# A change to a kernel

A Trainium2 kernel in raw Bass. Each change is traced through the code before it is run; then its result is given, and at the end why.

## The inputs

From the reference program:

~~~python
kernel_name = 'mk_adaln_d1_jaxref_r8_7fcaa9'
~~~

The reference program's inputs, by name, type and shape:

~~~text
L0_attn_x: float32 [8, 256, 256]
L0_attn_W_qkv: float32 [8192, 256]
L0_attn_W_z: float32 [4096, 256]
L0_attn_W_b: float32 [32, 256]
L0_attn_W_a: float32 [32, 256]
L0_attn_conv_w: float32 [8192, 4]
L0_attn_dt_bias: float32 [32]
L0_attn_A_log: float32 [32]
L0_attn_norm_w: float32 [128]
L0_attn_W_out: float32 [256, 4096]
L0_ffn_w_gate: float32 [256, 1024]
L0_ffn_w_up: float32 [256, 1024]
L0_ffn_w_down: float32 [1024, 256]
L0_c: float32 [8, 256]
L0_wmod: float32 [256, 1536]
~~~

## The kernel

This version passes the check below. Parts that the changes do not touch are left out, as marked.

~~~python
from collections import namedtuple
from contextlib import ExitStack
import concourse.bass as bass
from concourse import mybir
ALU = mybir.AluOpType
ACT = mybir.ActivationFunctionType
AXX = mybir.AxisListType.X
F32 = mybir.dt.float32
F16 = mybir.dt.float16
P = 128
HP = P // 2
B, T, C = 8, 256, 256
NK, PV = 16, 2
NV = NK * PV
TAPS = 4
FF = 1024
CK = C // P
BG = 2
NB = B // BG
CH = T // P
TL = BG * CH
TOK = BG * T
U = TL * PV
NT = B * CH
STEPS = NK * NB
# ... lines 26 to 31 stand in the diff
W_SCALE = 64.0
Y_SCALE = P ** 0.5 / (2.0 * W_SCALE * W_SCALE)
BETA, EG, NEGP, BSUF, KINDS = 0, 1, 2, 3, 4
QCOLS, ZCOL, OCOL, WCOLS = 512, 1024, 1536, 2048
Step = namedtuple("Step", "hp i")
def adaln_deltanet_ffn(nc, x, wh, nw, wba, dtb, alog, wgate, wup, wdown, cT, wmod, out):
    with ExitStack() as ctx:
        def sb(name, shape, dt=F32):
            return ctx.enter_context(nc.sbuf_tensor(name, shape, dt))
        S = {}
        def sig(name):
            if name not in S:
                S[name] = ctx.enter_context(nc.semaphore(name))
            return S[name]
        def need(eng, name, count):
            if isinstance(count, int) and count <= 0:
                return
            eng.wait_ge(sig(name), count)
        bank = [ctx.enter_context(nc.psum_tensor(f"bank{i}", [P, 512], F32)) for i in range(8)]
        bP, bB, bS, bL = bank[0:2], bank[2:4], bank[4:6], bank[6:8]
        ident = sb("ident", [P, P])
# ... lines 53 to 61 left out
        mhalf = sb("mhalf", [P, 16])
        eps = sb("eps", [P, 16])
# ... lines 64 to 66 left out
        modT = sb("modT", [P, CK * 6, B])
        h16 = sb("h16", [P, 2, CK, NB, TOK], F16)
        cols = sb("cols", [P, KINDS, NT, NV])
        g_cols = sb("g_cols", [P, 2, NT, NV], F16)
        y_acc = sb("y_acc", [P, NT, C])
        w_raw = sb("w_raw", [P, WCOLS + 4 * TAPS])
        w16 = sb("w16", [P, 2, 2, WCOLS], F16)
# ... lines 74 to 76 left out
        cc = sb("cc", [P, 4, TOK])
        n2 = sb("n2", [P, 4, 2, TL])
        n2m = sb("n2m", [P, 4, 2, TL])
        sq = sb("sq", [P, 2, TL, P])
        rn = sb("rn", [P, TL])
        kn = sb("kn", [P, 2, TL, P])
        knT = sb("knT", [P, 2, TL, P])
        qT = sb("qT", [P, 2, BG, P])
        v = sb("v", [P, 2, TL, PV, P])
        g_le = sb("g_le", [P, 2, U, P], F16)
        ae = sb("ae", [P, 2, U, P])
        at, e_raw = ae[:, 0], ae[:, 1]
        e_b = sb("e_b", [P, U, P + 1])
        pt = sb("pt", [P, 2, U, P])
# ... lines 91 to 95 left out
        yl = sb("yl", [P, NL, U, P], F16)
        hm = sb("hm", [P, U, P], F16)
        tt = sb("tt", [P, U, P])
        sol = sb("sol", [P, 6, BG * PV * P])
        us, u0, st, rr, u1, qs = (sol[:, i] for i in range(6))
        o = sb("o", [P, TL, PV, P])
        osq = sb("osq", [P, U, P])
        oss = sb("oss", [P, TL, PV])
        osc = sb("osc", [P, 2, TL, PV])
        zth = sb("zth", [P, TL, PV * P])
# ... lines 106 to 111 stand in the diff
                for b_ in (o[:].rearrange("p t v d -> p (t v d)"), flat(osq[:]), flat(zth[:]), flat(zg[:]))]
        xn = [flat(b_[:]).rearrange("p (t c) -> p t c", c=C) for b_ in (go, tt)]
        hT = y_acc[:].rearrange("p (b t) c -> p b (t c)", b=NB).rearrange("p b (k t) -> p b k t", k=CK)
        ba = sol[:, 0:2].rearrange("p i n -> p (i n)").rearrange("p (t h) -> p t h", h=2 * NV)
        ba_exp, ba_neg, ba_one, ba_dt = (sol[:, i].rearrange("p (t h) -> p t h", h=NV) for i in range(2, 6))
# ... lines 117 to 133 left out
        mod_rows = v[0:B].rearrange("p r t v d -> p (r t v d)")[:, 0:6 * C]
        gate_raw = mod_rows.rearrange("p (h i c) -> p h i c", h=2, i=3)[:, :, 2, :]
        gate_rows, g_sign = (kn[0:B, i].rearrange("p t s -> p (t s)").rearrange("p (h c) -> p h c", h=2) for i in range(2))
        g_abs = qT[0:B].rearrange("p r g s -> p (r g s)").rearrange("p (h c) -> p h c", h=2)
# ... lines 138 to 161 stand in the diff
            return s.hp * LOOP + s.i
        def head(s):
            return s.hp * 2 + s.i // NB
# ... lines 165 to 172 left out
        def lags(hp, i, most):
            found = []
            for lag in range(most + 1):
                n = None if not isinstance(hp, int) else hp * LOOP + i - lag
# ... lines 177 to 190 stand in the diff
            return ap.rearrange("p (b h s) -> p b h s", h=2, s=LEVELS[l])[:, :, 1, :]
        def lefts(ap, l):
# ... lines 193 to 197 left out
        def grid(bk):
            return bk[:].rearrange("p (u s) -> p u s", s=P)
        block = ctx.enter_context(nc.Block())
        @block.sync
        def _(sp):
            sp.dma_start(cT_sb, cT).then_inc(sig("cond_dma"), 16)
            sp.dma_start(x_in[0], x_t[0]).then_inc(sig("x_dma_0"), 16)
# ... lines 205 to 209 left out
            sp.dma_start(rows[:, 0:NV], dtb).then_inc(sig("setup_dma"), 16)
            sp.dma_start(rows[:, NV:2 * NV], alog).then_inc(sig("setup_dma"), 16)
            sp.dma_start(nw_sb[:], nw).then_inc(sig("setup_dma"), 16)
            sp.dma_start(w_raw[:], wh[0]).then_inc(sig("w_dma"), 16)
            sp.wait_ge(sig("gate_rows"), 5)
            sp.dma_start(gate_store, gate_rows.rearrange("p h c -> p (h c)")).then_inc(sig("gate_dma"), 16)
            def load_weights(head, count):
# ... lines 217 to 219 left out
                sp.dma_start(w_raw[:], src).then_inc(sig("w_dma"), 16)
            load_weights(1, 1)
            with sp.Fori(2, NK) as head:
# ... lines 223 to 255 stand in the diff
        def _(pool):
            gp = nc.gpsimd
            cst = sig("pool_const")
            gp.memset(ones[:], 1.0).then_inc(cst, 1)
            gp.memset(mhalf[:], -0.5).then_inc(cst, 1)
            gp.memset(eps[:], EPS_LN).then_inc(cst, 1)
            gp.memset(twoI[:], 2.0).then_inc(cst, 1)
            gp.memset(neg16[:], 0.0).then_inc(cst, 1)
            gp.memset(blockrows, 1.0).then_inc(cst, 1)
# ... lines 265 to 290 left out
                gp.tensor_tensor(ve[:, ts], mv[:, ts, 1], eps[:, 0:TL], ALU.add).then_inc(sig("ln_eps"), 1)
                pool.wait_ge(sig("ln_eps"), b + 1)
                gp.tensor_tensor(rstd[:, ts], ve[:, ts], mhalf[:, 0:TL], ALU.pow).then_inc(sig("ln_rstd"), 1)
# ... lines 294 to 341 left out
            def output_scale(s):
# ... lines 343 to 350 left out
                gp.tensor_tensor(osc[:, 1].rearrange("p t v -> p (t v)"), osc[:, 0].rearrange("p t v -> p (t v)"),
                                 mhalf[:, 0:U], ALU.pow).then_inc(sig("osc"), 1)
            def scaled_output(s):
# ... lines 354 to 357 left out
                gp.tensor_tensor(go[:], osq[:],
                                 osc[:, 1].rearrange("p t v -> p (t v)").unsqueeze(2).broadcast_to([P, U, P]),
                                 ALU.mult).then_inc(sig("go"), 1)
            def first_inverse(s):
                n = N(s)
                need(pool, "a1", n + 1)
# ... lines 364 to 369 stand in the diff
                if s1:
                    low_half(s1)
                if s3:
                    output_scale(s3)
                    scaled_output(s3)
                if s1:
                    first_inverse(s1)
                if s0:
# ... lines 378 to 389 stand in the diff
            def m(o_, l_, r_, start=True, stop=True):
                return mm(o_, l_, r_, start=start, stop=stop, skip_group_check=True)
            def tr(o_, i_, id_):
                return nc.tensor.transpose(o_, i_, id_)
# ... lines 394 to 409 left out
            for k in range(CK):
                for i in range(6):
                    c_ = i * C + k * P
# ... lines 413 to 445 left out
            def split_product(out_, left_, right_):
                steps = [(l_[a], r_[b]) for l_, r_ in zip(left_, right_) for a, b in ((0, 0), (0, 1), (1, 0))]
                for n_, (l_, r_) in enumerate(steps):
                    ins = m(out_, l_, r_, start=(n_ == 0), stop=(n_ == len(steps) - 1))
                return ins
# ... lines 451 to 469 left out
            def turn_output(h, s):
                need(pe, "go", N(s) + 1)
                for u in range(4 * h, 4 * h + 4):
                    ins = tr(bP[h][:, (u % 4) * P:(u % 4) * P + P], go[:, u], ident[:])
                ins.then_inc(sig("gt_ps"), 1)
# ... lines 475 to 576 left out
            def state(s):
                need(pe, "us", N(s) * 4 + 4)
                for g in range(BG):
                    ins = m(bS[1][:, g * C:g * C + C], kn[:, ring(s), 2 * g], us[:, g * C:g * C + C])
                ins.then_inc(sig("s_ps"), 1)
# ... lines 582 to 588 left out
            def key_state(s):
                need(pe, "st", N(s) + 1)
                for g in range(BG):
                    ins = m(bS[1][:, g * C:g * C + C], knT[:, ring(s), 2 * g + 1], st[:, g * C:g * C + C])
                ins.then_inc(sig("ks_ps"), 1)
            def query_state(s):
                need(pe, "o0", N(s) + 1)
                need(pe, "qk", N(s) + 1)
                for g in range(BG):
                    ins = m(bS[0][:, g * C:g * C + C], qT[:, ring(s), g], st[:, g * C:g * C + C])
                ins.then_inc(sig("qs_ps"), 1)
# ... lines 600 to 623 left out
            def bank_turn_output(h, s0, s3):
                if s0:
                    need(pe, f"conv{2 + h}", N(s0) * 3 + 3)
                else:
                    need(pe, "zg", min((N(s3) + 1) * 2 + h + 1, STEPS * 2 - 1 + h))
                    need(pe, "ya", (N(s3) - 1) * 2 + h + 1)
# ... lines 630 to 642 left out
            def body(s0, s1, s2, s3):
# ... lines 644 to 731 left out
                if s1:
# ... lines 733 to 735 left out
                    level_left(3, s1)
                    bank_z(1, s0, s3)
# ... lines 738 to 788 stand in the diff
            act.wait_ge(sig("cond_dma"), 48)
            A(c_th, cT_sb, ACT.Tanh, scale=0.5).then_inc(sig("silu_c"), 1)
            for n_ in range(3):
                act.wait_ge(sig("mod_ps"), n_ + 1)
                A(mod_rows[:, n_ * 512:n_ * 512 + 512], bank[3 + n_][0:B, :], ACT.Copy).then_inc(sig("mod_copied"), 1)
            act.wait_ge(sig("rows_ps"), 1)
            A(expA, bank[2][:, NV:2 * NV], ACT.Exp).then_inc(sig("rows_ready"), 1)
            A(dtb_b, bank[2][:, 0:NV], ACT.Copy).then_inc(sig("rows_ready"), 1)
            act.wait_ge(sig("modT_ready"), 1)
            for b in range(NB):
                for k in range(CK):
                    act.wait_ge(sig("xnT_ps"), b * CK + k + 1)
                    for g in range(BG):
                        s_ = b * BG + g
                        A(hT[:, b, k, g * T:g * T + T], bank[k][:, g * T:g * T + T], ACT.Identity,
                          scale=modT[:, k * 6 + 1, s_:s_ + 1], bias=modT[:, k * 6, s_:s_ + 1]).then_inc(sig("hT"), 1)
# ... lines 805 to 807 left out
            for q in range(4):
                A(w16[:, 0, 0, q * 512:q * 512 + 512], w_raw[:, q * 512:q * 512 + 512], ACT.Copy,
                  scale=W_SCALE).then_inc(sig("w_hi"), 1)
# ... lines 811 to 885 left out
            def inverse_left(l, s):
                need(act, "left_ps", N(s) * NL + l + 1)
                A(lefts(inv[:, ring(s)], l), halves(bL[0], l), ACT.Copy).then_inc(sig("x_ready"), 1)
            def inverse_right(l, s):
                need(act, "right_ps", N(s) * NL + l + 1)
                A(rights(invT[:, ring(s)], l), halves(bL[1], l), ACT.Copy).then_inc(sig("xt_ready"), 1)
            def refined(s):
                n = N(s)
                need(act, "u1_ps", n)
                for h in range(2):
                    need(act, "tm_ps", n * 2 + h + 1)
                    A(tt[:, 4 * h:4 * h + 4], grid(bS[h]), ACT.Copy).then_inc(sig("tt"), 1)
# ... lines 898 to 908 left out
            def state_kept(s):
                n = N(s)
                need(act, "s_ps", n + 1)
                need(act, "qs_ps", n)
                A(st, bS[1][:], ACT.Copy).then_inc(sig("st"), 1)
            def first_output(s):
                n = N(s)
                need(act, "o0_ps", n + 1)
                need(act, "zo", n)
                A(o[:].rearrange("p (g c) v d -> p g c (v d)", c=CH)[:, :, 0, :],
                  bS[0][:].rearrange("p (g n) -> p g n", g=BG), ACT.Copy).then_inc(sig("o0"), 1)
# ... lines 920 to 928 left out
            def second_kept(s):
                n = N(s)
                need(act, "u1_ps", n + 1)
                need(act, "o1_ps", n)
                A(u1, bS[1][:], ACT.Copy).then_inc(sig("u1"), 1)
# ... lines 934 to 946 left out
            def output_high(h, s):
                n = N(s)
                need(act, "gt_ps", n * 2 + h + 1)
                need(act, "y_ps", (n - 1) * 2 + h + 1)
                A(goT16[:, 0, 4 * h:4 * h + 4], grid(bP[h]), ACT.Copy, scale=nw_sb[:, 0:1]).then_inc(sig("gh"), 1)
            def body(s0, s1, s2, s3):
# ... lines 953 to 1009 left out
                if s1:
                    z_tanh(0, s1)
                    inverse_left(3, s1)
                if s0:
                    high_half(s0)
# ... lines 1015 to 1047 stand in the diff
            def silu_condition():
                dve.wait_ge(sig("silu_c"), 1)
                V.tensor_scalar(c_th, c_th, 1.0, 0.5, ALU.add, ALU.mult).then_inc(sig("silu_c"), 1)
                dve.wait_ge(sig("silu_c"), 2)
                V.tensor_tensor(silu_c, c_th, cT_sb, ALU.mult).then_inc(sig("silu_c"), 1)
            def layernorm_stats(b):
                dve.wait_ge(sig(f"x_dma_{b}"), 16)
                for t in range(TL):
                    V.bn_stats(stats[:, b * TL + t, :], x_in[b][:, t, :]).then_inc(sig("ln_stats"), 1)
                dve.wait_ge(sig("ln_stats"), (b + 1) * TL)
                for t in range(TL):
                    V.bn_aggr(mv[:, b * TL + t, :], stats[:, b * TL + t, :]).then_inc(sig("ln_aggr"), 1)
# ... lines 1060 to 1174 left out
                V.tensor_reduce(n2[:, blk(s), i], sq[:, i], AXX, ALU.add).then_inc(sig("n2"), 1)
# ... lines 1176 to 1264 left out
            def output_sums(s):
                n = N(s)
                need(dve, "osq", n + 1)
                need(dve, "osc", (n - 1) * 2 + 1)
                V.tensor_reduce(oss[:].rearrange("p t v -> p (t v)"), osq[:], AXX, ALU.add).then_inc(sig("oss"), 1)
# ... lines 1270 to 1276 left out
            def output_low(h, s):
                n = N(s)
                need(dve, "gh", n * 2 + h + 1)
                V.scalar_tensor_tensor(goT16[:, 1, 4 * h:4 * h + 4], grid(bP[h]), nw_sb[:, 0:1],
                                       goT16[:, 0, 4 * h:4 * h + 4], ALU.mult, ALU.subtract).then_inc(sig("gw"), 1)
# ... lines 1282 to 1286 left out
                    V.tensor_copy(dst, bP[h][:]).then_inc(sig("ya"), 1)
                else:
                    need(dve, "ya", (n - NB) * 2 + h + 1)
                    V.tensor_tensor(dst, dst, bP[h][:], ALU.add).then_inc(sig("ya"), 1)
            def body(s0, s1, s2, s3):
# ... lines 1292 to 1345 left out
                if s1:
                    z_gate(0, s1)
                    level_rows(4, s1)
                if s0:
# ... lines 1350 to 1436 stand in the diff
    import concourse.bacc as bacc
    from concourse.bass_utils import run_bass_kernel_spmd
    a = {k.replace("L0_", ""): np.asarray(v) for k, v in inputs.items()}
    qd = NK * P
# ... lines 1441 to 1446 left out
    for h in range(NK):
        vs = slice(h * PV * P, (h + 1) * PV * P)
        q, k, vv = wq[h * P:(h + 1) * P], wq[qd + h * P:qd + (h + 1) * P], wq[2 * qd:][vs]
# ... lines 1450 to 1475 left out
~~~

## The check

Each version is built for the chip and then run in the instruction-level simulator with its race detector on. The run must end, and the outputs must be finite and agree with the reference within bounds. A version can fail by a data race, a semaphore race, a deadlock, NaN or inf, wrong values, a read of memory that it has not written, or a refusal by the build. The simulator fills memory that was never written with NaN and refuses most reads of bytes that still belong to an earlier tile. The race detector takes semaphore waits and drains, with what follows from them, as order. Queue order serves between TensorE's matmuls and transposes, except in the row-tile case below; on another engine it does not order a compute instruction's write after an earlier compute instruction's read, whatever the distance. It also counts as data races, when nothing orders them, two engines on one PSUM bank and 32-partition quadrant, reads included; two matmuls from different row tiles of one tiling mode into one bank and quadrant; and two Pool instructions in which different Q7 cores both read or both write the same 16 partitions, the cores being counted from each operand's start partition. A wait on an engine's compute instruction covers its earlier compute instructions. Most reads of SBUF or PSUM bytes last written under another tensor's name are refused, padding included.

## Change 1, to the kernel above

~~~diff
--- before.py
+++ after.py
@@ -26,6 +26,9 @@
 LOOP = 2 * NB
 LEVELS = (2, 4, 8, 16, 32, 64)
 NL = len(LEVELS)
+PLANES = 4
+UNITS = NT
+HEADROOM = TL + 1
 NEG = -30000.0
 EPS_LN, EPS_RMS, EPS_K2 = 1e-5, 1e-6, 1e-24
 GUARD = 0.25
@@ -106,6 +109,7 @@
         zg = sb("zg", [P, TL, PV * P])
         go = sb("go", [P, U, P])
         goT16 = sb("goT16", [P, 2, U, P], F16)
+        f_small = sb("f_small", [P, 2 * TL * 10])
         def flat(ap):
             return ap.rearrange("p u s -> p (u s)")
         x_in = [b_.rearrange("p (t c) -> p t c", c=C)
@@ -138,24 +142,30 @@
         blockrows = yl[:, :, 0, :]
         same = hm
         gate_store = nc.dram_tensor("gate_store", (B, 2 * C), F32, kind="Internal").ap()
-        wg_sb = w_raw[:, 0:WCOLS].rearrange("p (k n) -> p k n", k=CK)
-        wu_sb = cc[:].rearrange("p i t -> p (i t)").rearrange("p (k n) -> p k n", k=CK)
+        wg_raw = w_raw[:, 0:WCOLS]
+        cc_flat = cc[:].rearrange("p i t -> p (i t)")
+        wu_raw = cc_flat
         wd_sb = ae[:].rearrange("p i u s -> p (i u s)").rearrange("p (f c) -> p f c", c=C)
-        gates = pt[:].rearrange("p r u s -> p (r u s)").rearrange("p (g h c) -> p g h c", g=4, h=2)
+        wg_parts = [w16[:, 0, a].rearrange("p (k n) -> p k n", k=CK) for a in range(2)]
+        wu_flat = [g_le[:].rearrange("p r u s -> p (r u s)"), yl[:, 0:2].rearrange("p l u s -> p (l u s)")]
+        wu_parts = [w_.rearrange("p (k n) -> p k n", k=CK) for w_ in wu_flat]
+        gates_a = pt[:].rearrange("p r u s -> p (r u s)").rearrange("p (g c) -> p g c", c=C)
+        gates_f = sol[:, 0:4].rearrange("p i n -> p (i n)").rearrange("p (g c) -> p g c", c=C)
         x_f = [v[:, i].rearrange("p t v d -> p (t v d)").rearrange("p (t c) -> p t c", c=C) for i in range(2)]
-        xn_f = flat(tt[:]).rearrange("p (t c) -> p t c", c=C)
-        h_ffn = [sol[:, 2 * i:2 * i + 2] for i in range(2)]
-        f_th, f_a, f_h, f_s = flat(osq[:]), flat(go[:]), flat(zth[:]), flat(zg[:])
-        f_sT = o[:].rearrange("p t v d -> p (t v) d")
-        f_adj = yl[:, 0].rearrange("p u s -> p (u s)").rearrange("p (i n) -> p i n", i=4)
-        f_part = yl[:, 1].rearrange("p u s -> p (u s)").rearrange("p (i n) -> p i n", i=4)
-        f_keep = yl[:, 2].rearrange("p u s -> p (u s)").rearrange("p (i n) -> p i n", i=4)
-        f_two = flat(yl[:, 3])[:, 0:512].rearrange("p (i n) -> p i n", i=2)
+        xn_f = w_raw[:, 0:WCOLS].rearrange("p (t c) -> p t c", c=C)
+        h_f = sq[:].rearrange("p r t s -> p (r t s)").rearrange("p (t k s) -> p t k s", k=CK, s=P)
+        f_rank_in, f_th = cc_flat[:, 0:1024], cc_flat[:, 1024:2048]
+        f_gate, f_up = flat(tt[:]), knT[:].rearrange("p r t s -> p (r t s)")
+        f_h = [kn[:].rearrange("p r t s -> p (r t s)"), flat(e_b[:])[:, 0:1024]]
+        f_s = [o[:].rearrange("p t v d -> p (t v d)"), flat(osq[:]), flat(zth[:]), flat(zg[:])]
+        f_adj, f_part, f_keep = (yl[:, i].rearrange("p u s -> p (u s)").rearrange("p (i n) -> p i n", i=PLANES)
+                                 for i in (2, 3, 4))
+        f_two = flat(yl[:, 5])[:, 0:512].rearrange("p (i n) -> p i n", i=2)
         yo = [sol[:, 4][:, 0:C], sol[:, 4][:, C:2 * C]]
-        f_stats = sol[:, 5][:, 0:6 * TL].rearrange("p (t s) -> p t s", s=6)
-        f_mv = sol[:, 5][:, 32:32 + 2 * TL].rearrange("p (t s) -> p t s", s=2)
-        f_ve = sol[:, 5][:, 48:48 + TL]
-        f_rstd = sol[:, 5][:, 64:64 + TL]
+        f_stats = f_small[:, 0:6 * 8].rearrange("p (t s) -> p t s", s=6)
+        f_mv = f_small[:, 48:64].rearrange("p (t s) -> p t s", s=2)
+        f_ve = f_small[:, 64:72]
+        f_rstd = f_small[:, 72:80]
         x_t = x.rearrange("(n t p) c -> n p t c", p=P, t=TL)
         out_t = out.rearrange("(n p) c -> n p c", p=P)
         def N(s):
@@ -177,14 +187,16 @@
                 found.append(Step(hp, i - lag) if n is None or 0 <= n < STEPS else None)
             return found
         MOST = 3
-        def all_steps(eng, body):
+        def all_steps(eng, body, last_bodies):
             for i in range(LOOP):
                 body(*lags(0, i, MOST))
             with eng.Fori(1, STEPS // LOOP - 1) as hp:
                 for i in range(LOOP):
                     body(*lags(hp, i, MOST))
-            for i in range(LOOP + MOST):
+            for i in range(LOOP + 1):
                 body(*lags(STEPS // LOOP - 1, i, MOST))
+            for i in range(LOOP + 1, LOOP + MOST):
+                last_bodies(*lags(STEPS // LOOP - 1, i, MOST)[2:])
         def left(ap, l):
             return ap.rearrange("p (b h s) -> p b h s", h=2, s=LEVELS[l])[:, :, 0, :]
         def right(ap, l):
@@ -223,33 +235,39 @@
                 load_weights(head, head)
             sp.wait_ge(sig("w_lo"), NK * 4)
             sp.wait_ge(sig("wc"), NK)
-            sp.dma_start(wg_sb, wgate).then_inc(sig("ffn_dma"), 16)
+            sp.dma_start(wg_raw, wgate.rearrange("p k n -> p (k n)")).then_inc(sig("w_dma"), 16)
+            sp.wait_ge(sig("gate_dma"), 16)
+            def load_inputs(b):
+                sp.dma_start(x_f[b % 2], x_t[b]).then_inc(sig(f"f_x_{b % 2}"), 16)
+            def load_gates(dst, kind, half):
+                rows_ = gate_store[4 * half:4 * half + 4, kind * C:kind * C + C]
+                return sp.dma_start(dst[:, 4 * half:4 * half + 4], rows_.unsqueeze(0).broadcast_to([P, 4, C]))
             sp.wait_ge(sig("vt_ps"), STEPS * 2)
             sp.wait_ge(sig("kq_ps"), STEPS)
             sp.wait_ge(sig("qk"), STEPS)
-            sp.dma_start(wu_sb, wup).then_inc(sig("ffn_dma"), 16)
+            sp.wait_ge(sig("rr"), (STEPS - 1) * 4)
+            sp.wait_ge(sig("u0_ps"), STEPS - 1)
+            load_inputs(0)
+            sp.wait_ge(sig("o1_ps"), STEPS - 1)
+            load_gates(gates_a, 0, 0).then_inc(sig("f_ga"), 16)
+            sp.dma_start(wu_raw, wup.rearrange("p k n -> p (k n)")).then_inc(sig("wu_dma"), 16)
             sp.wait_ge(sig("al"), STEPS)
             sp.wait_ge(sig("ah"), STEPS)
             sp.wait_ge(sig("eb"), STEPS)
-            sp.dma_start(wd_sb, wdown).then_inc(sig("ffn_dma"), 16)
-            sp.wait_ge(sig("gate_dma"), 16)
-            def load_block(b):
-                need(sp, "x2_ready", (b - 1) * TL)
-                need(sp, "yo_ready", (b - 1) * TL)
-                sp.dma_start(x_f[b % 2], x_t[b]).then_inc(sig(f"ffn_in_{b % 2}"), 16)
-                for g in range(BG):
-                    sp.dma_start(gates[:, (b % 2) * BG + g].rearrange("p h c -> p (h c)"),
-                                 gate_store[b * BG + g].unsqueeze(0).broadcast_to([P, 2 * C])
-                                 ).then_inc(sig(f"ffn_in_{b % 2}"), 16)
+            sp.dma_start(wd_sb, wdown).then_inc(sig("wd_dma"), 16)
             sp.wait_ge(sig("rr"), STEPS * 4)
+            sp.wait_ge(sig("u0_ps"), STEPS)
+            load_inputs(1)
             sp.wait_ge(sig("o1_ps"), STEPS)
-            for b in range(2):
-                load_block(b)
-            for t in range(NT):
-                if t % TL == 0 and 0 < t // TL < NB - 1:
-                    load_block(t // TL + 1)
-                sp.wait_ge(sig("yo_ready"), t + 1)
-                sp.dma_start(out_t[t], yo[t % 2]).then_inc(sig(f"out_dma_{t % 2}"), 16)
+            load_gates(gates_a, 0, 1).then_inc(sig("f_ga"), 16)
+            for half in range(2):
+                load_gates(gates_f, 1, half).then_inc(sig("f_gf"), 16)
+            for j in range(NT):
+                if j % TL == 0 and j // TL + 2 < NB:
+                    need(sp, "x2_ready", j + TL)
+                    load_inputs(j // TL + 2)
+                sp.wait_ge(sig("yo_ready"), j + 1)
+                sp.dma_start(out_t[j], yo[j % 2]).then_inc(sig(f"out_dma_{j % 2}"), 16)
             for i in range(2):
                 sp.wait_ge(sig(f"out_dma_{i}"), NT // 2 * 16)
         @block.gpsimd
@@ -364,6 +382,35 @@
                 need(pool, "tm_ps", (n - 1) * 2)
                 gp.tensor_tensor(invT[:, ring(s)], maskT1[:].unsqueeze(1).broadcast_to([P, U, P]), a1[:, ring(s)],
                                  ALU.mult).then_inc(sig("it"), 1)
+            def add_input(j):
+                pool.wait_ge(sig("x2_mul"), j + 1)
+                pool.wait_ge(sig(f"f_x_{j // TL % 2}"), (j // TL // 2 + 1) * 16)
+                gp.tensor_tensor(y_acc[:, j], y_acc[:, j], x_f[j // TL % 2][:, j % TL], ALU.add).then_inc(sig("x2_ready"), 1)
+            def hidden_rstd(j):
+                pool.wait_ge(sig("ln_aggr"), NT + j + 1)
+                need(pool, "xn", NT + j - 7 if j > 7 else 0)
+                r_ = slice(j % 8, j % 8 + 1)
+                gp.tensor_tensor(f_ve[:, r_], f_mv[:, j % 8, 1:2], eps[:, 0:1], ALU.add).then_inc(sig("ln_eps"), 1)
+                pool.wait_ge(sig("ln_eps"), NB + j + 1)
+                gp.tensor_tensor(f_rstd[:, r_], f_ve[:, r_], mhalf[:, 0:1], ALU.pow).then_inc(sig("ln_rstd"), 1)
+            def hidden_low(j):
+                b, ts = j // TL, slice(j % TL * P, j % TL * P + P)
+                pool.wait_ge(sig("f_hi"), j + 1)
+                gp.tensor_tensor(h16[:, 1, :, b, ts], h_f[:, j % 4], h16[:, 0, :, b, ts], ALU.subtract).then_inc(sig("f_lo"), 1)
+            def hidden_product(u):
+                need(pool, "f_s", u - 1)
+                if u == 0:
+                    pool.wait_ge(sig("s_ps"), STEPS)
+                elif u == 1:
+                    pool.wait_ge(sig("pt"), STEPS)
+                for hf in range(2):
+                    hs = slice(hf * 512, hf * 512 + 512)
+                    pool.wait_ge(sig("f_silu"), u * 2 + hf + 1)
+                    pool.wait_ge(sig("f_up"), u * 2 + hf + 1)
+                    gp.tensor_tensor(f_h[u % 2][:, hs], f_gate[:, hs], f_up[:, hs], ALU.mult).then_inc(sig("f_h"), 1)
+            def add_residual(j):
+                pool.wait_ge(sig("yo_mul"), j + 1)
+                gp.tensor_tensor(yo[j % 2], yo[j % 2], y_acc[:, j], ALU.add).then_inc(sig("yo_ready"), 1)
             def body(s0, s1, s2, s3):
                 if s3:
                     gate_output(s3)
@@ -378,12 +425,35 @@
                     decay_operand(s0)
                     key_norm(s0)
                     decay_beta(s0)
-            all_steps(pool, body)
-            for b in range(NB):
-                pool.wait_ge(sig("f_aggr"), (b + 1) * TL)
-                gp.tensor_tensor(f_ve, f_mv[:, :, 1], eps[:, 0:TL], ALU.add).then_inc(sig("f_eps"), 1)
-                pool.wait_ge(sig("f_eps"), b + 1)
-                gp.tensor_tensor(f_rstd, f_ve, mhalf[:, 0:TL], ALU.pow).then_inc(sig("f_rstd"), 1)
+            def last_bodies(s2, s3):
+                gate_output(s3)
+                if not s2:
+                    for j in range(TL):
+                        hidden_low(j)
+                output_scale(s3)
+                scaled_output(s3)
+                if s2:
+                    for j in range(TL):
+                        add_input(j)
+                    for j in range(TL):
+                        hidden_rstd(j)
+                else:
+                    add_input(TL)
+                    hidden_rstd(TL)
+            all_steps(pool, body, last_bodies)
+            hidden_product(0)
+            for u in range(UNITS):
+                if u >= 3:
+                    add_residual(u - 3)
+                if u + 1 < UNITS:
+                    hidden_product(u + 1)
+                if u + 4 < NT:
+                    hidden_low(u + 4)
+                if u + 5 < NT:
+                    add_input(u + 5)
+                    hidden_rstd(u + 5)
+            for j in range(UNITS - 3, UNITS):
+                add_residual(j)
         @block.tensor
         def _(pe):
             mm = nc.tensor.matmul
@@ -738,51 +808,110 @@
                     z_rows(1, s1)
                     level_rows(4, s1)
                     level_right(3, s1)
-            all_steps(pe, body)
-            def turn_hidden(b):
+            def turn_hidden(j):
+                pe.wait_ge(sig("xn"), NT + j + 1)
+                if j < TL:
+                    bk = bank[2 + j // 2]
+                    pe.wait_ge(sig("iv"), STEPS * 2)
+                    pe.wait_ge(sig("pt"), STEPS)
+                    pe.wait_ge(sig("vv"), STEPS * 2)
+                else:
+                    bk = bank[1]
+                    pe.wait_ge(sig("ya"), STEPS * 2)
+                    need(pe, "f_hT", (j - 1) * CK)
                 for k in range(CK):
-                    if k == 0:
-                        pe.wait_ge(sig("f_xn"), (b + 1) * TL)
-                        need(pe, "f_hT", b * CK * BG)
-                    else:
-                        pe.wait_ge(sig("f_hT"), (b * CK + k) * BG)
-                    for t in range(TL):
-                        ins = tr(bank[1][:, t * P:t * P + P], xn_f[:, t, k * P:k * P + P], ident[:])
-                    ins.then_inc(sig("f_xnT_ps"), 1)
-            def gate_up(t):
-                b, i = t // TL, t % TL
-                pe.wait_ge(sig("f_hT"), (b + 1) * CK * BG)
-                need(pe, "f_h", t * 2)
-                for w_, bk in ((wg_sb, bank[2:4]), (wu_sb, bank[4:6])):
-                    for hf in range(2):
-                        for k in range(CK):
-                            ins = m(bk[hf][:], h_ffn[b % 2][:, k, i * P:i * P + P], w_[:, k, hf * 512:hf * 512 + 512],
-                                    start=(k == 0), stop=(k == CK - 1))
-                        ins.then_inc(sig("gu_ps"), 1)
-            def down(t):
-                pe.wait_ge(sig("f_s"), t + 1)
-                need(pe, "f_sT", t * 2)
-                for hf in range(2):
-                    for i in range(4):
-                        c_ = (hf * 4 + i) * P
-                        ins = tr(bank[6 + hf][:, i * P:i * P + P], f_s[:, c_:c_ + P], ident[:])
-                    ins.then_inc(sig("f_sT_ps"), 1)
-                need(pe, "yo_mul", t)
-                for hf in range(2):
-                    pe.wait_ge(sig("f_sT"), t * 2 + hf + 1)
-                    for i in range(4 * hf, 4 * hf + 4):
-                        ins = m(bank[0][:, 0:C], f_sT[:, i, :], wd_sb[:, i, :], start=(i == 0), stop=(i == 7))
-                ins.then_inc(sig("down_ps"), 1)
-            pe.wait_ge(sig("ya"), STEPS * 2)
-            turn_hidden(0)
-            pe.wait_ge(sig("ffn_dma"), 48)
-            gate_up(0)
-            for t in range(NT):
-                if t + 1 < NT:
-                    gate_up(t + 1)
-                if t % TL == 2 and t // TL + 1 < NB:
-                    turn_hidden(t // TL + 1)
-                down(t)
+                    c_ = (j % 2) * C + k * P
+                    ins = tr(bk[:, c_:c_ + P], xn_f[:, j % 8, k * P:k * P + P], ident[:])
+                ins.then_inc(sig("f_xnT_ps"), 1)
+            def expand(bk, parts, u):
+                b, q, hh = u // TL, u // 2, u % 2
+                ts = slice(q % BG * T, q % BG * T + T)
+                for p_ in range(PLANES):
+                    cols_ = slice(p_ * C + hh * P, p_ * C + hh * P + P)
+                    ins = split_product(bk[p_ // 2][:, (p_ % 2) * T:(p_ % 2) * T + T],
+                                        [[parts[a][:, k, cols_] for a in range(2)] for k in range(CK)],
+                                        [[h16[:, a, k, b, ts] for a in range(2)] for k in range(CK)])
+                    if p_ % 2:
+                        yield ins
+            def gate(u):
+                pe.wait_ge(sig("f_lo"), (u // 2 + 1) * 2)
+                pe.wait_ge(sig("w_lo"), NK * 4 + 4)
+                if u == 0:
+                    pe.wait_ge(sig("f_hT"), TL * CK)
+                elif u == 1:
+                    pe.wait_ge(sig("oo"), STEPS)
+                    pe.wait_ge(sig("u1"), STEPS)
+                need(pe, "f_silu", (u - 1) * 2)
+                for ins in expand(bank[2 + u % 2 * 2:4 + u % 2 * 2], wg_parts, u):
+                    ins.then_inc(sig("gate_ps"), 1)
+            def up(u):
+                if u == 0:
+                    pe.wait_ge(sig("w_lo"), NK * 4 + 8)
+                    pe.wait_ge(sig("x_ready"), STEPS * NL)
+                    pe.wait_ge(sig("xt_ready"), STEPS * NL)
+                    pe.wait_ge(sig("ym"), STEPS * NL)
+                need(pe, "f_up", u * 2)
+                for ins in expand(bank[6:8], wu_parts, u):
+                    ins.then_inc(sig("up_ps"), 1)
+            def down_part(j, hh, first, last):
+                bk = bank[1] if j == NT - 1 else bank[0]
+                u = j // 2 * 2 + hh
+                need(pe, "f_s", u + 1)
+                if first:
+                    pe.wait_ge(sig("wd_dma"), 16)
+                    pe.wait_ge(sig("ya"), STEPS * 2)
+                    need(pe, "yo_mul", j - 1)
+                s_ = f_s[u % 4].rearrange("p (i n) -> p i n", i=PLANES)
+                for p_ in range(PLANES):
+                    ins = m(bk[:, (j % 2) * C:(j % 2) * C + C], s_[:, p_, j % 2 * P:j % 2 * P + P], wd_sb[:, 2 * p_ + hh, :],
+                            start=(first and p_ == 0), stop=(last and p_ == PLANES - 1))
+                if last:
+                    ins.then_inc(sig("down_ps"), 1)
+            def down(j):
+                down_part(j, 0, True, False)
+                down_part(j, 1, False, True)
+            def last_bodies(s2, s3):
+                if s2:
+                    level_right(4, s2)
+                    level_left(4, s2)
+                    level_rows(5, s2)
+                    level_left(5, s2)
+                    level_right(5, s2)
+                    residue(s2)
+                    refine(s2)
+                    first_values(s2)
+                else:
+                    gate(0)
+                    up(0)
+                bank_turn_output(0, None, s3)
+                turn_output(0, s3)
+                if s2:
+                    state(s2)
+                    first_output(s2)
+                    key_state(s2)
+                bank_turn_output(1, None, s3)
+                turn_output(1, s3)
+                if s2:
+                    query_state(s2)
+                    second_values(s2)
+                    second_output(s2)
+                project_output(0, s3)
+                project_output(1, s3)
+                if s2:
+                    for j in range(TL):
+                        turn_hidden(j)
+            all_steps(pe, body, last_bodies)
+            for u in range(UNITS):
+                if u + 1 < UNITS:
+                    gate(u + 1)
+                    up(u + 1)
+                if u >= 2:
+                    down(u - 2)
+                if u + 4 < NT:
+                    turn_hidden(u + 4)
+            for hh in range(2):
+                for j in (NT - 2, NT - 1):
+                    down_part(j, hh, hh == 0, hh == 1)
         @block.scalar
         def _(act):
             A = nc.scalar.activation
@@ -1015,33 +1144,87 @@
                 if s1:
                     z_tanh(1, s1)
                     inverse_right(3, s1)
-            all_steps(act, body)
-            def hidden_turned(b):
-                need(act, "gu_ps", (b - 1) * TL * 4)
+            def gate_weights_high():
+                act.wait_ge(sig("w_dma"), (NK + 1) * 16)
+                need(act, "y_ps", (STEPS - NB) * 2)
+                need(act, "z_ps", (STEPS - NB) * 2)
+                for q in range(4):
+                    qs_ = slice(q * 512, q * 512 + 512)
+                    A(w16[:, 0, 0, qs_], wg_raw[:, qs_], ACT.Copy, scale=W_SCALE).then_inc(sig("w_hi"), 1)
+            def up_weights_high():
+                act.wait_ge(sig("wu_dma"), 16)
+                need(act, "e_ps", STEPS * 2)
+                for q in range(4):
+                    qs_ = slice(q * 512, q * 512 + 512)
+                    A(wu_flat[0][:, qs_], wu_raw[:, qs_], ACT.Copy, scale=W_SCALE).then_inc(sig("w_hi"), 1)
+            def hidden_turned(j):
+                b, g, ts = j // TL, j // CH, slice(j % TL * P, j % TL * P + P)
+                act.wait_ge(sig("f_xnT_ps"), j + 1)
+                need(act, "f_lo", j - 3)
+                if j == 0:
+                    act.wait_ge(sig("n2"), STEPS * 2)
+                    act.wait_ge(sig("z_ps"), STEPS * 2)
+                bk = bank[2 + j // 2] if j < TL else bank[1]
                 for k in range(CK):
-                    act.wait_ge(sig("f_xnT_ps"), b * CK + k + 1)
-                    for g in range(BG):
-                        s_ = b * BG + g
-                        A(h_ffn[b % 2][:, k, g * T:g * T + T], bank[1][:, g * T:g * T + T], ACT.Identity,
-                          scale=modT[:, k * 6 + 4, s_:s_ + 1], bias=modT[:, k * 6 + 3, s_:s_ + 1]).then_inc(sig("f_hT"), 1)
-            def gate_tanh(t):
-                need(act, "f_silu", t * 2)
+                    c_ = (j % 2) * C + k * P
+                    A(h_f[:, j % 4, k], bk[:, c_:c_ + P], ACT.Identity, scale=modT[:, k * 6 + 4, g:g + 1],
+                      bias=modT[:, k * 6 + 3, g:g + 1]).then_inc(sig("f_hT"), 1)
+                act.wait_ge(sig("f_hT"), (j + 1) * CK)
+                A(h16[:, 0, :, b, ts], h_f[:, j % 4], ACT.Copy).then_inc(sig("f_hi"), 1)
+            def gate_tanh(u):
+                if u == 0:
+                    act.wait_ge(sig("w_lo"), NK * 4 + 8)
+                need(act, "f_silu", u * 2)
                 for hf in range(2):
-                    act.wait_ge(sig("gu_ps"), t * 4 + hf + 1)
-                    A(f_th[:, hf * 512:hf * 512 + 512], bank[2 + hf][:], ACT.Tanh, scale=0.5).then_inc(sig("f_tanh"), 1)
-            def selected_turned(t):
-                need(act, "down_ps", t)
+                    act.wait_ge(sig("gate_ps"), u * 2 + hf + 1)
+                    A(f_th[:, hf * 512:hf * 512 + 512], bank[2 + u % 2 * 2 + hf][:], ACT.Tanh,
+                      scale=0.5 / W_SCALE).then_inc(sig("f_tanh"), 1)
+            def up_kept(u):
+                if u == 0:
+                    act.wait_ge(sig("ks_ps"), STEPS)
+                need(act, "f_h", u * 2)
                 for hf in range(2):
-                    act.wait_ge(sig("f_sT_ps"), t * 2 + hf + 1)
-                    A(f_sT[:, 4 * hf:4 * hf + 4], grid(bank[6 + hf]), ACT.Copy).then_inc(sig("f_sT"), 1)
-            hidden_turned(0)
-            gate_tanh(0)
-            for t in range(NT):
-                if t + 1 < NT:
-                    gate_tanh(t + 1)
-                if t % TL == 2 and t // TL + 1 < NB:
-                    hidden_turned(t // TL + 1)
-                selected_turned(t)
+                    act.wait_ge(sig("up_ps"), u * 2 + hf + 1)
+                    A(f_up[:, hf * 512:hf * 512 + 512], bank[6 + hf][:], ACT.Copy,
+                      scale=1.0 / (W_SCALE * W_SCALE)).then_inc(sig("f_up"), 1)
+            def magnitude(u):
+                need(act, "f_adj", u * 3)
+                act.wait_ge(sig("f_h"), u * 2 + 2)
+                A(f_rank_in, f_h[u % 2], ACT.Abs).then_inc(sig("f_abs"), 1)
+            def last_bodies(s2, s3):
+                if s2:
+                    inverse_left(4, s2)
+                    inverse_right(4, s2)
+                    inverse_left(5, s2)
+                    inverse_right(5, s2)
+                    gate_weights_high()
+                    refined(s2)
+                    first_kept(s2)
+                else:
+                    for j in range(TL):
+                        hidden_turned(j)
+                    gate_tanh(0)
+                    up_kept(0)
+                output_high(0, s3)
+                if s2:
+                    state_kept(s2)
+                    first_output(s2)
+                output_high(1, s3)
+                if s2:
+                    query_part(s2)
+                    second_kept(s2)
+                    output_squares(s2)
+                    up_weights_high()
+            all_steps(act, body, last_bodies)
+            magnitude(0)
+            for u in range(UNITS):
+                if u + 1 < UNITS:
+                    gate_tanh(u + 1)
+                    up_kept(u + 1)
+                if u + 4 < NT:
+                    hidden_turned(u + 4)
+                if u + 1 < UNITS:
+                    magnitude(u + 1)
         @block.vector
         def _(dve):
             V = nc.vector
@@ -1350,87 +1533,125 @@
                     unit_system(s0)
                 if s1:
                     z_gate(1, s1)
-            all_steps(dve, body)
-            def residual(b):
-                dve.wait_ge(sig("ya"), STEPS * 2)
-                dve.wait_ge(sig(f"ffn_in_{b % 2}"), (b // 2 + 1) * 48)
-                for t in range(TL):
-                    y_ = y_acc[:, b * TL + t]
-                    V.scalar_tensor_tensor(y_, y_, Y_SCALE, gates[:, (b % 2) * BG + t // CH, 0], ALU.mult,
-                                           ALU.mult).then_inc(sig("x2_mul"), 1)
-                for t in range(TL):
-                    y_ = y_acc[:, b * TL + t]
-                    dve.wait_ge(sig("x2_mul"), b * TL + t + 1)
-                    V.tensor_tensor(y_, y_, x_f[b % 2][:, t], ALU.add).then_inc(sig("x2_ready"), 1)
-            def hidden_stats(b):
-                for t in range(TL):
-                    dve.wait_ge(sig("x2_ready"), b * TL + t + 1)
-                    need(dve, "f_rstd", b)
-                    V.bn_stats(f_stats[:, t, :], y_acc[:, b * TL + t]).then_inc(sig("f_stats"), 1)
-                dve.wait_ge(sig("f_stats"), (b + 1) * TL)
-                for t in range(TL):
-                    V.bn_aggr(f_mv[:, t, :], f_stats[:, t, :]).then_inc(sig("f_aggr"), 1)
-            def hidden_normed(b):
-                dve.wait_ge(sig("f_rstd"), b + 1)
-                need(dve, "f_xnT_ps", b * CK)
-                for t in range(TL):
-                    V.tensor_scalar(xn_f[:, t, :], y_acc[:, b * TL + t], f_mv[:, t, 0:1], f_rstd[:, t:t + 1],
-                                    ALU.subtract, ALU.mult).then_inc(sig("f_xn"), 1)
-            def hidden(t):
+            def gate_weights_low(q):
+                dve.wait_ge(sig("w_hi"), NK * 4 + q + 1)
+                qs_ = slice(q * 512, q * 512 + 512)
+                V.scalar_tensor_tensor(w16[:, 0, 1, qs_], wg_raw[:, qs_], W_SCALE, w16[:, 0, 0, qs_], ALU.mult,
+                                       ALU.subtract).then_inc(sig("w_lo"), 1)
+            def up_weights_low(q):
+                dve.wait_ge(sig("w_hi"), NK * 4 + 4 + q + 1)
+                need(dve, "left_ps", STEPS * NL)
+                need(dve, "right_ps", STEPS * NL)
+                qs_ = slice(q * 512, q * 512 + 512)
+                V.scalar_tensor_tensor(wu_flat[1][:, qs_], wu_raw[:, qs_], W_SCALE, wu_flat[0][:, qs_], ALU.mult,
+                                       ALU.subtract).then_inc(sig("w_lo"), 1)
+            def gated(j):
+                dve.wait_ge(sig("ya"), (STEPS - NB + j // TL + 1) * 2)
+                dve.wait_ge(sig("f_ga"), (j // 8 + 1) * 16)
+                V.scalar_tensor_tensor(y_acc[:, j], y_acc[:, j], Y_SCALE, gates_a[:, j // CH], ALU.mult,
+                                       ALU.mult).then_inc(sig("x2_mul"), 1)
+            def hidden_stats(j):
+                dve.wait_ge(sig("x2_ready"), j + 1)
+                need(dve, "ln_rstd", NB + j - 7 if j > 7 else 0)
+                V.bn_stats(f_stats[:, j % 8], y_acc[:, j]).then_inc(sig("ln_stats"), 1)
+                dve.wait_ge(sig("ln_stats"), NT + j + 1)
+                V.bn_aggr(f_mv[:, j % 8], f_stats[:, j % 8]).then_inc(sig("ln_aggr"), 1)
+            def hidden_normed(j):
+                dve.wait_ge(sig("ln_rstd"), NB + j + 1)
+                if j == 0:
+                    dve.wait_ge(sig("w_lo"), NK * 4 + 4)
+                need(dve, "f_xnT_ps", j - 7)
+                V.tensor_scalar(xn_f[:, j % 8], y_acc[:, j], f_mv[:, j % 8, 0:1], f_rstd[:, j % 8:j % 8 + 1],
+                                ALU.subtract, ALU.mult).then_inc(sig("xn"), 1)
+            def silu(u):
+                if u == 0:
+                    dve.wait_ge(sig("u1_ps"), STEPS)
+                need(dve, "f_h", u * 2)
                 for hf in range(2):
-                    dve.wait_ge(sig("f_tanh"), t * 2 + hf + 1)
+                    dve.wait_ge(sig("f_tanh"), u * 2 + hf + 1)
                     hs = slice(hf * 512, hf * 512 + 512)
-                    V.scalar_tensor_tensor(f_a[:, hs], f_th[:, hs], 1.0, bank[2 + hf][:], ALU.add,
+                    V.scalar_tensor_tensor(f_gate[:, hs], f_th[:, hs], 1.0, bank[2 + u % 2 * 2 + hf][:], ALU.add,
                                            ALU.mult).then_inc(sig("f_silu"), 1)
-                for hf in range(2):
-                    dve.wait_ge(sig("f_silu"), t * 2 + hf + 1)
-                    dve.wait_ge(sig("gu_ps"), t * 4 + 2 + hf + 1)
-                    need(dve, "f_s", t)
-                    hs = slice(hf * 512, hf * 512 + 512)
-                    V.tensor_tensor(f_h[:, hs], f_a[:, hs], bank[4 + hf][:], ALU.mult).then_inc(sig("f_h"), 1)
-            def two_of_four(t):
-                r_ = t * 8
-                dve.wait_ge(sig("f_h"), t * 2 + 2)
-                V.scalar_tensor_tensor(f_a, f_h, -1.0, f_h, ALU.mult, ALU.max).then_inc(sig("f_rank"), 1)
-                dve.wait_ge(sig("f_rank"), r_ + 1)
-                a4 = f_a.rearrange("p (f n) -> p f n", f=4)
-                h4 = f_h.rearrange("p (f n) -> p f n", f=4)
-                s4 = f_s.rearrange("p (f n) -> p f n", f=4)
-                V.tensor_tensor(f_adj[:, 1:4], a4[:, 0:3], a4[:, 1:4], ALU.is_ge).then_inc(sig("f_rank"), 1)
-                V.tensor_tensor(f_adj[:, 0], a4[:, 0], a4[:, 3], ALU.is_lt).then_inc(sig("f_rank"), 1)
-                V.tensor_tensor(f_two, a4[:, 0:2], a4[:, 2:4], ALU.is_ge).then_inc(sig("f_rank"), 1)
-                dve.wait_ge(sig("f_rank"), r_ + 4)
+            def compare(u):
+                dve.wait_ge(sig("f_abs"), u + 1)
+                need(dve, "f_keep", u)
+                a4 = f_rank_in.rearrange("p (f n) -> p f n", f=PLANES)
+                V.tensor_tensor(f_adj[:, 1:4], a4[:, 0:3], a4[:, 1:4], ALU.is_ge).then_inc(sig("f_adj"), 1)
+                V.tensor_tensor(f_adj[:, 0], a4[:, 0], a4[:, 3], ALU.is_lt).then_inc(sig("f_adj"), 1)
+                V.tensor_tensor(f_two, a4[:, 0:2], a4[:, 2:4], ALU.is_ge).then_inc(sig("f_adj"), 1)
+            def count(u):
+                dve.wait_ge(sig("f_adj"), u * 3 + 3)
                 V.scalar_tensor_tensor(f_part[:, 0:2], f_adj[:, 1:3], -1.0, f_two, ALU.add,
-                                       ALU.add).then_inc(sig("f_rank"), 1)
-                V.tensor_tensor(f_part[:, 2], f_adj[:, 3], f_two[:, 0], ALU.subtract).then_inc(sig("f_rank"), 1)
-                V.tensor_tensor(f_part[:, 3], f_adj[:, 0], f_two[:, 1], ALU.subtract).then_inc(sig("f_rank"), 1)
-                dve.wait_ge(sig("f_rank"), r_ + 7)
-                V.tensor_tensor(f_keep, f_part, f_adj, ALU.subtract).then_inc(sig("f_rank"), 1)
-                dve.wait_ge(sig("f_rank"), r_ + 8)
-                need(dve, "f_sT_ps", t * 2)
+                                       ALU.add).then_inc(sig("f_part"), 1)
+                V.tensor_tensor(f_part[:, 2], f_adj[:, 3], f_two[:, 0], ALU.subtract).then_inc(sig("f_part"), 1)
+                V.tensor_tensor(f_part[:, 3], f_adj[:, 0], f_two[:, 1], ALU.subtract).then_inc(sig("f_part"), 1)
+                dve.wait_ge(sig("f_part"), u * 3 + 3)
+                need(dve, "f_s", u)
+                V.tensor_tensor(f_keep, f_part, f_adj, ALU.subtract).then_inc(sig("f_keep"), 1)
+            def select(u):
+                if u == 0:
+                    dve.wait_ge(sig("zo"), STEPS)
+                elif u == 1:
+                    dve.wait_ge(sig("go"), STEPS)
+                dve.wait_ge(sig("f_keep"), u + 1)
+                need(dve, "down_ps", (u // 2 - 1) * 2)
+                h4 = f_h[u % 2].rearrange("p (f n) -> p f n", f=PLANES)
+                s4 = f_s[u % 4].rearrange("p (f n) -> p f n", f=PLANES)
                 V.scalar_tensor_tensor(s4, f_keep, 0.0, h4, ALU.is_ge, ALU.mult).then_inc(sig("f_s"), 1)
-            def add_down(t):
-                dve.wait_ge(sig("down_ps"), t + 1)
-                need(dve, f"out_dma_{t % 2}", t // 2 * 16)
-                V.tensor_tensor(yo[t % 2], bank[0][:, 0:C], gates[:, ((t // TL) % 2) * BG + t % TL // CH, 1],
+            def gate_down(j):
+                dve.wait_ge(sig("down_ps"), j + 1)
+                dve.wait_ge(sig("f_gf"), 32)
+                need(dve, f"out_dma_{j % 2}", j // 2 * 16)
+                bk = bank[1] if j == NT - 1 else bank[0]
+                V.tensor_tensor(yo[j % 2], bk[:, (j % 2) * C:(j % 2) * C + C], gates_f[:, j // CH],
                                 ALU.mult).then_inc(sig("yo_mul"), 1)
-                dve.wait_ge(sig("yo_mul"), t + 1)
-                V.tensor_tensor(yo[t % 2], yo[t % 2], y_acc[:, t], ALU.add).then_inc(sig("yo_ready"), 1)
-            residual(0)
-            hidden_stats(0)
-            hidden_normed(0)
-            hidden(0)
-            for t in range(NT):
-                b = t // TL + 1
-                two_of_four(t)
-                if t + 1 < NT:
-                    hidden(t + 1)
-                if t % TL == 1 and b < NB:
-                    residual(b)
-                    hidden_stats(b)
-                if t % TL == 2 and b < NB:
-                    hidden_normed(b)
-                add_down(t)
+            def last_bodies(s2, s3):
+                if s2:
+                    level_rows(5, s2)
+                    correction(s2)
+                    for j in range(TL):
+                        gated(j)
+                    gate_weights_low(0)
+                    gate_weights_low(1)
+                else:
+                    silu(0)
+                output_low(0, s3)
+                if s2:
+                    second_rest(s2)
+                output_low(1, s3)
+                if s2:
+                    gate_weights_low(2)
+                    gate_weights_low(3)
+                    for j in range(TL):
+                        hidden_stats(j)
+                    second_output(s2)
+                    for j in range(TL):
+                        hidden_normed(j)
+                    output_sums(s2)
+                add_output(0, s3)
+                add_output(1, s3)
+                if s2:
+                    for q in range(4):
+                        up_weights_low(q)
+                    gated(TL)
+                    hidden_stats(TL)
+            all_steps(dve, body, last_bodies)
+            for u in range(UNITS):
+                if u >= 3:
+                    gate_down(u - 3)
+                if u + 5 < NT:
+                    gated(u + 5)
+                compare(u)
+                if u + 1 < UNITS:
+                    silu(u + 1)
+                if u + 4 < NT:
+                    hidden_normed(u + 4)
+                count(u)
+                if u + 5 < NT:
+                    hidden_stats(u + 5)
+                select(u)
+            for j in range(UNITS - 3, UNITS):
+                gate_down(j)
 _OUT = (B, T, C)
 def kernel(**inputs):
     import numpy as np
~~~

### Trace

1. The diff, in order.
 - Constants: PLANES=4, UNITS=NT=16, and HEADROOM, which is never used.
 - `f_small`: a new 80-float tensor for the statistics.
 - Views: gate weights move to w16 slot 0, up weights to g_le and yl[0:2], and down weights stay in ae. Gates move to pt and sol[0:4], xn_f to w_raw, h_f to sq. The FFN temporaries move to cc, tt, knT, kn, e_b, o, osq, zth, zg and yl[2:6].
 - all_steps: the last two bodies become `last_bodies`.
 - SP: new loads on w_dma, wu_dma, wd_dma, f_x_0/1, f_ga and f_gf.
 - Pool: add_input, hidden_rstd, hidden_low, hidden_product, add_residual.
 - PE: turn_hidden (banks 2, 3, 1), gate (banks 2-5), up (banks 6, 7), down (bank 0, with bank 1 for j=15).
 - ACT and DVE: weight splits, tanh, up copy, magnitude, rank, select, gate_down.

2. Do the step counts still cover all steps? LOOP=8 and STEPS=64. The tail runs i=0..8 in `body`; i=8 gives s1=63, s2=62, s3=61. At i=9, last_bodies gets (63, 62), and at i=10 it gets (None, 63). Every stage runs once per step.

3. Shapes. pt holds 2*8*128=2048 floats, eight gates of 256. sol[0:4] holds 2048, also eight. w_raw gives eight rows of 256, and sq gives 4*2*128. In `expand`, `cols_ = slice(p_ * C + hh * P, ...)` puts feature p_*256+hh*128+partition on the partitions, which matches `wd_sb[:, 2 * p_ + hh, :]`. Unit u covers sample u//2, and tile j reads units j//2*2+hh. The values line up.

4. Can f_ga>=16 be met by mixed increments? The second gates_a load waits for `o1_ps` at 64. The bodies that would show how this depends on DVE's second_rest are left out. second_rest is issued after gated(3), so the names suggest the order holds, but the unseen lines do not prove it.

5. x_f reuse: load_inputs(2) needs x2_ready 4, and load_inputs(3) needs 8. add_input(12), at Pool u=7, needs the load that SP issues after yo_ready 4. add_residual(3) at Pool u=6 supplies that, so there is no cycle.

6. Does `f_mv[:, j % 8]` get overwritten by DVE after a DVE read with no wait between? hidden_stats(8) waits x2_ready 9, which follows from x2_mul 9, that is gated(8) at DVE u=3. hidden_normed(0) was issued long before, and a wait on an engine's compute instruction covers its earlier compute instructions. f_ve and f_rstd are closed by xn at NT+j-7. The f_xnT_ps wait of j-7 closes xn_f.

7. The w16 slot 0 overwrite: head 14 ends at step 59, and y_ps and z_ps at 120 cover that step. DVE's low part waits for w_hi, so it inherits both. For h16, hidden_turned(0) waits z_ps 128, and the write to half 1 waits f_hi.

8. Bank 1 in turn_hidden: tiles j-1 and j share the bank in different column halves, and `need(pe, "f_hT", (j - 1) * CK)` covers only tiles up to j-2. Can ACT still be reading tile j-1? For j=5, PE waits xn NT+6, from hidden_normed(5) at DVE u=1. Before it, DVE runs compare(1), which waits f_abs 2. ACT issues magnitude(1) after hidden_turned(4), so tile 4's reads are finished. In general compare(j-4) waits for magnitude(j-4), which follows hidden_turned(j-1). The bank is safe by that chain.

9. Gate banks alternate: gate(u) waits f_silu (u-1)*2, so silu(u-2) has left the same pair, and silu itself waits for tanh. up(u) waits f_up u*2, so both banks 6 and 7 have been read. These close.

10. Bank 0 in down has the same half-bank layout: `bk[:, (j % 2) * C:(j % 2) * C + C]` with `need(pe, "yo_mul", j - 1)`. That wait proves gate_down(j-2), not gate_down(j-1). Does another chain help, as in step 8? Take j=1.
 - PE loop u=2 issues down(0), which posts down_ps 1, then turn_hidden(6).
 - PE loop u=3 issues gate(4), up(4), then down(1) into bank 0 columns 256:512. Its yo_mul count is 0, so `need` emits nothing.
 - DVE gate_down(0) is the first item of DVE loop u=3. It waits down_ps 1 and reads bank 0 columns 0:256.

11. The waits PE meets between down(0) and down(1), besides the fixed ones on ya, w_lo and wd_dma that it has already passed:
 - turn_hidden(6): xn NT+7, from hidden_normed(6) at DVE u=2, and f_hT 10, from tile 4.
 - gate(4): f_lo 6, from hidden_low(5) at Pool u=1, and f_silu 6, from silu(2) at DVE u=1.
 - up(4): f_up 8, from up_kept(3) at ACT u=2, whose f_h 6 comes from hidden_product(2).
 - down(1): f_s 2, from select(1) at DVE u=1.
 None follows anything in DVE loop u=3. DVE's gate_down(0) read and PE's down(1) write to bank 0 are unordered.

12. A middle trip, j=8: down(8) is at PE u=10 and needs yo_mul 7 and f_s 10, from select(9) at DVE u=9. gate_down(7) is at DVE u=10. up(11) needs f_up 22, from up_kept(10), whose f_h 20 is hidden_product(9). The same gap appears. At the end, down_part(14) waits yo_mul 13 while gate_down(13), which posts 14, may be reading bank 0. Only j=15 moves to bank 1.

13. The Trainium skill's PSUM page says TensorE writing and VectorE reading one bank and quadrant collide even on disjoint columns. Both accesses cover all 128 partitions, so the column halves give no protection.

14. Remaining places: gates_f and yo overwrite sol after o1_ps 64. f_s uses four buffers with down_ps (u//2-1)*2, which covers the tiles that read unit u-4. No deadlock shows in the loops, since each wait points to an earlier trip. Whether xn counted 16 before the FFN is in left-out lines.

15. Weighing: the wait structure and layout otherwise hold where printed. The bank 0 overlap between down(j) and gate_down(j-1) has no ordering edge on any schedule, and the detector counts it. The forecast is a PSUM bank race, first at down(1) against gate_down(0).

Verdict before the run: it fails with a data race (chance of passing: 8 in 100).

### Result

The version failed with a data race.

~~~text
PsumBankConflict: PSUM bank conflict (core 0): Activation READ(bank2) and the earlier PE WRITE(bank2) both use PSUM bank 2, partitions 0-31, and nothing orders them: the earlier instruction is PE instruction #20032 and engine Activation is only synchronized with PE instructions through #20030.
Prior Instruction I-11204 :  PE Matmult out=[dt.float32@bank2_set+384:[[512, 128], [1, 128]]] in=[dt.float32@ident_set:[[128, 128], [1, 128]], dt.float32@w_raw_set+384:[[2064, 128], [1, 128]]] start_tensor_calc=True stop_tensor_calc=True is_transpose=True tile_size=(128, 128) tile_position=(0, 0)  update:S[f_xnT_ps]++1
Current Instruction I-15697 : ACT Activation wait:S[z_ps]>=128 out=[dt.float32@sq_set:[[1024, 128], [1, 128]]] in=[dt.float32@bank2_set:[[512, 128], [1, 128]], dt.float32@modT_set+24:[[96, 128], [1, 1]], dt.float32@modT_set+32:[[96, 128], [1, 1]], 0] func=ActivationFunctionType.Identity  update:S[f_hT]++1
~~~

## Trying a fix

The current access is `hidden_turned(0)` on ACT, reading `bank2_set`; the prior one is PE #20032, the second transpose of `turn_hidden(1)`, at `bank2_set+384`. `bank[2 + j // 2]` puts tiles 0 and 1 in bank 2, 2 and 3 in bank 3. `act.wait_ge(sig("f_xnT_ps"), j + 1)`, set by the change, counts only tile 0 at j=0, hence #20030; tile 1 may still be writing the other columns. ACT must wait for both tiles of a pair, though for j>=4 only one at a time is queued. The same slip stands in `down_part`, as steps 10 to 13 found: `yo_mul` j-1 leaves `gate_down(j-1)` reading bank 0. It needs count j, except that tile 15, in bank 1, must stay at 14.

~~~diff
--- before.py
+++ after.py
@@ -861,5 +861,5 @@
                     pe.wait_ge(sig("wd_dma"), 16)
                     pe.wait_ge(sig("ya"), STEPS * 2)
-                    need(pe, "yo_mul", j - 1)
+                    need(pe, "yo_mul", min(j, NT - 2))
                 s_ = f_s[u % 4].rearrange("p (i n) -> p i n", i=PLANES)
                 for p_ in range(PLANES):
@@ -1160,5 +1160,5 @@
             def hidden_turned(j):
                 b, g, ts = j // TL, j // CH, slice(j % TL * P, j % TL * P + P)
-                act.wait_ge(sig("f_xnT_ps"), j + 1)
+                act.wait_ge(sig("f_xnT_ps"), j // 2 * 2 + 2 if j < TL else j + 1)
                 need(act, "f_lo", j - 3)
                 if j == 0:
~~~

Counts 2 and 4 put both writers of banks 2 and 3 before ACT's reads; PE issues all four turns without needing those reads. Count j lets `gate_down(j-1)` leave bank 0 before `down(j)`, and that read needs only the previous trip's `down_ps`. The cap at 14 avoids a cycle at tile 15, whose first half precedes `down_ps` 15. Bank 1 closes by step 8. Left-out waits, chiefly around `f_ga`, remain the risk. Chance of passing: 77 in 100.

The patched version passed the check.

The run confirms both counts together in the simulator, not on a chip; neither hunk was run alone. The patch cures the fault, giving up ACT's start on an even early tile before its partner's turns and PE's overlap of `down(j)` with `gate_down(j-1)`.

"must stay at 14": tile 15 uses bank 1, so a lower count serves too; 15 deadlocks. "needs only the previous trip's `down_ps`": `gate_down` also waits for `f_gf` and `out_dma`. "Bank 1 closes by step 8": step 8 orders only the turns there; ACT's read of tile 15 comes before `down_part(15)` by the `f_lo` count of 16 in `gate(14)`.

## Why change 1 failed

The check's text decides: two engines on one PSUM bank and quadrant need an order, whatever the columns. The Trainium skill's PSUM page says such reads mostly return wrong data, so values on a chip would be at risk whenever the two overlap in time; not run. Before the change, `turn_hidden` posted one count after the TL transposes of each `k` and waited for ACT's reads before the next, and `down(t)` waited for `yo_mul` t. The same rule covers bank 0.

The trace in hindsight. The outcome was reached by another pair than the reported one. Steps 10 to 13 decided it, with bank 0. Their counts hold on recount: down(1) has no `yo_mul` wait while gate_down(0) may read, a second fault that the report did not show and that was not run alone. The patched version orders that pair as well.

Step 8 examined only bank 1 and missed tiles 0 to 3.

Step 15, "otherwise hold where printed": banks 2 and 3 had no such order. "first at down(1) against gate_down(0)": the report is tile 1's transpose against ACT's tile 0 read.

Step 14, "each wait points to an earlier trip": `magnitude(u + 1)` waits for `f_h` from `hidden_product(u + 1)` of Pool's same trip.

Step 4's doubt about `f_ga` rested on left-out lines; the pass supports its order in the simulator.

To carry over. When a change packs several tiles into one PSUM bank and 32-partition quadrant with a semaphore count per tile, check that any two accesses to it from different engines are ordered one way or the other, reads and other columns included. Check the first trips' own banks as well as the steady loop's.
